# First full kernel: two chained residual layers (LoRA gated MLP, then per-sequence channel mix) with hand-placed semaphores on all five engines

A Trainium2 kernel in raw Bass, reviewed for correctness before it was run.

## The reference

~~~python
import numpy as np
import jax
import jax.numpy as jnp
def _softmax(x, axis=-1):
    return jax.nn.softmax(x, axis=axis)
def _gelu(x):
    return jax.nn.gelu(x, approximate=True)
def _silu(x):
    return jax.nn.silu(x)
def _sigmoid(x):
    return jax.nn.sigmoid(x)
def _layernorm(x, axis=-1, eps=1e-05):
    m = jnp.mean(x, axis=axis, keepdims=True)
    v = jnp.var(x, axis=axis, keepdims=True)
    return (x - m) / jnp.sqrt(v + eps)
def _scatter_add(tgt, idx, src, axis=0):
    return tgt.at[idx].add(src)
def _segment_sum(src, seg, n):
    return jax.ops.segment_sum(src, seg, n)
kernel_name = 'mk_cond_resid_d2_seqx_r8_4ebedf'
def setup_inputs(seed: int=0):
    np.random.seed(seed)
    _w = jnp.asarray
    def _rec_inputs():
        import jax
        import jax.numpy as jnp
        _rk = jax.random.key(seed)
        x = 7.22e-05 + 1 * jax.random.normal(jax.random.fold_in(_rk, 1), (64, 32, 512), jnp.float32)
        _lenS = 32 - jax.random.randint(jax.random.fold_in(_rk, 7), (64,), 0, max(1, 32 // 4) + 1, jnp.int32)
        _lenS2 = 32 - jax.random.randint(jax.random.fold_in(_rk, 8), (64,), 0, max(1, 32 // 4) + 1, jnp.int32)
        itok_B_2_6 = jax.random.randint(jax.random.fold_in(_rk, 11), (64,), 2, 7, jnp.int32)
        itok_B_0_15 = jax.random.randint(jax.random.fold_in(_rk, 12), (64,), 0, 16, jnp.int32)
        return (x, itok_B_2_6, itok_B_0_15)
    x, itok_B_2_6, itok_B_0_15 = _rec_inputs()
    def _L0_cond_setup():
        import jax, jax.numpy as jnp
        import numpy as np
        B, N, H, F = (4, 64, 512, 1376)
        L, R, RANK = (1, 16, 16)
        SCALE = 0.5
        key = jax.random.key(seed)
        ks = jax.random.split(key, 12)
        nrm = lambda k, shape, fan: jax.random.normal(k, shape, jnp.float32) * fan ** (-0.5)
        inp = {'x': jax.random.normal(ks[0], (B, N, H), jnp.float32), 'W_gate': nrm(ks[1], (F, H), H), 'W_up': nrm(ks[2], (F, H), H), 'W_down': nrm(ks[3], (H, F), F), 'A_gate': nrm(ks[4], (L, R, RANK, H), H), 'B_gate': nrm(ks[5], (L, R, F, RANK), RANK), 'A_up': nrm(ks[6], (L, R, RANK, H), H), 'B_up': nrm(ks[7], (L, R, F, RANK), RANK), 'A_down': nrm(ks[8], (L, R, RANK, F), F), 'B_down': nrm(ks[9], (L, R, H, RANK), RANK), 'lora_indices': jax.random.randint(ks[10], (B,), 0, R), 'layer_idx': 0}
        return inp
    _L0_cond_all = _L0_cond_setup()
    _L0_cond_in = {k: v for k, v in _L0_cond_all.items() if k in ('W_gate', 'W_up', 'W_down', 'A_gate', 'B_gate', 'A_up', 'B_up', 'A_down', 'B_down')}
    del _L0_cond_all
    def _L1_cond_setup():
        import jax, jax.numpy as jnp
        import numpy as np
        B, C, T = (64, 32, 512)
        S, D = (16, 32)
        key = jax.random.key(seed)
        k1, k2, k3 = jax.random.split(key, 3)
        x = jax.random.normal(k1, (B, C, T), dtype=jnp.float32)
        condition = jax.random.randint(k2, (B,), 0, S, dtype=jnp.int64)
        bound = float(np.sqrt(6.0 / C))
        weights = jax.random.uniform(k3, (S, C, D), dtype=jnp.float32, minval=-bound, maxval=bound)
        return {'x': x, 'condition': condition, 'weights': weights}
    _L1_cond_all = _L1_cond_setup()
    _L1_cond_in = {k: v for k, v in _L1_cond_all.items() if k in ('weights',)}
    del _L1_cond_all
    return {'x': x, 'itok_B_2_6': itok_B_2_6, 'itok_B_0_15': itok_B_0_15, 'L0_cond_W_gate': _L0_cond_in['W_gate'], 'L0_cond_W_up': _L0_cond_in['W_up'], 'L0_cond_W_down': _L0_cond_in['W_down'], 'L0_cond_A_gate': _L0_cond_in['A_gate'], 'L0_cond_B_gate': _L0_cond_in['B_gate'], 'L0_cond_A_up': _L0_cond_in['A_up'], 'L0_cond_B_up': _L0_cond_in['B_up'], 'L0_cond_A_down': _L0_cond_in['A_down'], 'L0_cond_B_down': _L0_cond_in['B_down'], 'L1_cond_weights': _L1_cond_in['weights']}
def reference(x, itok_B_2_6, itok_B_0_15, L0_cond_W_gate, L0_cond_W_up, L0_cond_W_down, L0_cond_A_gate, L0_cond_B_gate, L0_cond_A_up, L0_cond_B_up, L0_cond_A_down, L0_cond_B_down, L1_cond_weights):
    import jax
    import jax.numpy as jnp
    def _L0_cond_ref(x, W_gate, W_up, W_down, A_gate, B_gate, A_up, B_up, A_down, B_down, lora_indices, layer_idx):
        import jax, jax.numpy as jnp
        import numpy as np
        B, N, H, F = (4, 64, 512, 1376)
        L, R, RANK = (1, 16, 16)
        SCALE = 0.5
        def lora_add(base, inp, A, B):
            Ab = A[layer_idx][lora_indices]
            Bb = B[layer_idx][lora_indices]
            t = jnp.einsum('bri,bni->bnr', Ab, inp)
            return base + jnp.einsum('bor,bnr->bno', Bb, t) * SCALE
        gate = lora_add(jnp.einsum('bnh,fh->bnf', x, W_gate), x, A_gate, B_gate)
        up = lora_add(jnp.einsum('bnh,fh->bnf', x, W_up), x, A_up, B_up)
        act = jax.nn.silu(gate) * up
        down = lora_add(jnp.einsum('bnf,hf->bnh', act, W_down), act, A_down, B_down)
        return down
    def _L1_cond_ref(x, condition, weights):
        import jax, jax.numpy as jnp
        import numpy as np
        B, C, T = (64, 32, 512)
        S, D = (16, 32)
        W = weights[condition]
        return jnp.einsum('bct,bcd->bdt', x, W)
    x = x + _L0_cond_ref(x, L0_cond_W_gate, L0_cond_W_up, L0_cond_W_down, L0_cond_A_gate, L0_cond_B_gate, L0_cond_A_up, L0_cond_B_up, L0_cond_A_down, L0_cond_B_down, itok_B_2_6, 0)
    x = x + _L1_cond_ref(x, itok_B_0_15, L1_cond_weights)
    return x
_drawn_inputs = setup_inputs
def setup_inputs(seed=0):
    import zlib
    import numpy as np
    out = dict(_drawn_inputs(seed))
    spreads = {}
    factors = {}
    for name, (base, spread) in spreads.items():
        noise = np.random.default_rng([zlib.crc32(name.encode()), seed]).standard_normal(out[name].shape)
        drawn = base * np.exp(spread * noise) if base else spread * noise
        out[name] = jnp.asarray(drawn.astype(out[name].dtype))
    for name, factor in factors.items():
        out[name] = (out[name] * factor).astype(out[name].dtype)
    return out
~~~

## The kernel

A first version; none has passed the check yet.

The kernel keeps all MLP weights resident in SBUF as hi/lo float32r pairs and walks 16 tiles of four sequences. The gate, up and down weight products are built from hi·hi, hi·lo and lo·hi terms so that float32r matmuls approach fp32 accuracy. Adapter and mixing rows are gathered per tile by indirect DMA. Low-rank terms are masked per sequence and accumulated into the same PSUM groups, and the tail of tile t-1 (down LoRA, residual, mix, store) is overlapped with the head of tile t.

~~~python
from contextlib import ExitStack
import concourse.bass as bass
from concourse import mybir
F32 = mybir.dt.float32
F32R = mybir.dt.float32r
I32 = mybir.dt.int32
ALU = mybir.AluOpType
ACT = mybir.ActivationFunctionType
P = 128
SEQS, CH, H = 64, 32, 512
F = 1376
ADAPTERS, RANK = 16, 16
LORA_SCALE = 0.5
TILE_SEQS = P // CH
TILES = SEQS // TILE_SEQS
KH = H // P
RR = TILE_SEQS * RANK
SECTIONS = [(0, 512), (512, 512), (1024, F - 1024)]
NS = len(SECTIONS)
CHUNKS = [(c * P, min(P, F - c * P)) for c in range(-(-F // P))]
NC = len(CHUNKS)
A_GU = KH * 2 * RANK
A_ROW = A_GU + NC * RANK
B_ROW = 2 * F + H
WD = H + RR
HALF = WD // 2
PIECE = 1024
SLOTS = 3
def weight_pieces():
    pieces = []
    for c0, n in SECTIONS:
        for m in ("gate", "up"):
            for half in range(2):
                pieces.append((m, KH * c0 + half * 2 * n, 2 * n))
    for c in range(0, NC, 2):
        if c + 1 < NC and CHUNKS[c + 1][1] == P:
            pieces.append(("down", c, 2))
        else:
            pieces += [("down", i, 1) for i in range(c, min(c + 2, NC))]
    return pieces
PIECES = weight_pieces()
SECTION_PIECES = [4 * (s + 1) for s in range(NS)]
def section_of(chunk):
    return min(chunk // 4, NS - 1)
def build(nc, x, xT, w_gate, w_up, w_down, a_rows, b_rows, mix_rows, which, mult, lane, out):
    with ExitStack() as ctx:
        def sb(name, shape, dt=F32):
            return ctx.enter_context(nc.sbuf_tensor(name, shape, dt))
        def bank(name):
            return ctx.enter_context(nc.psum_tensor(name, [P, 512], F32))
        def sem(name):
            return ctx.enter_context(nc.semaphore(name))
        w_hi = {m: sb(f"w_{m}_hi", [P, KH * F], F32R) for m in ("gate", "up")}
        w_lo = {m: sb(f"w_{m}_lo", [P, KH * F], F32R) for m in ("gate", "up")}
        wd_hi = sb("wd_hi", [P, NC, WD], F32R)
        wd_lo = sb("wd_lo", [P, NC, WD], F32R)
        landing = sb("landing", [P, SLOTS, PIECE])
        a_raw = sb("a_raw", [P, TILE_SEQS, A_ROW])
        a_gu = sb("a_gu", [P, KH, 2, 2 * RR], F32R)
        b_raw = sb("b_raw", [RR, B_ROW])
        b_gu = sb("b_gu", [P, 2 * F], F32R)
        b_dn = sb("b_dn", [P, H], F32R)
        xT_raw = sb("xT_raw", [P, KH * P])
        xT_hi = sb("xT_hi", [P, KH * P], F32R)
        xT_lo = sb("xT_lo", [P, KH * P], F32R)
        x_sb = sb("x_sb", [P, H])
        out_sb = sb("out_sb", [P, H])
        t_mid = sb("t_mid", [P, 2 * RR])
        t_sum = sb("t_sum", [P, 2 * RR])
        t_gu = sb("t_gu", [P, 2, 2 * RR])
        t_dn = sb("t_dn", [P, 2 * RR])
        tT_hi = sb("tT_hi", [P, 2, P], F32R)
        tT_lo = sb("tT_lo", [P, 2, P], F32R)
        tdT_hi = sb("tdT_hi", [P, P], F32R)
        tdT_lo = sb("tdT_lo", [P, P], F32R)
        act = [sb(f"act{i}", [P, 512]) for i in range(2)]
        actT_hi = sb("actT_hi", [P, NC, P], F32R)
        actT_lo = sb("actT_lo", [P, NC, P], F32R)
        mix_raw = sb("mix_raw", [P, CH])
        mix_w = sb("mix_w", [P, P])
        ident = sb("ident", [P, P])
        mask = sb("mask", [P, RR])
        which_sb = sb("which_sb", [P, TILES, TILE_SEQS + 2], I32)
        mult_sb = sb("mult_sb", [P, TILE_SEQS + 2], I32)
        lane_sb = sb("lane_sb", [P, TILE_SEQS + 2], I32)
        scaled = sb("scaled", [P, TILES, TILE_SEQS + 2], I32)
        rows = sb("rows", [P, TILES, TILE_SEQS + 2], I32)
        rows_now = sb("rows_now", [P, TILE_SEQS + 2], I32)
        ps_gate = [bank(f"ps_gate{i}") for i in range(2)]
        ps_up = [bank(f"ps_up{i}") for i in range(2)]
        ps_down = [bank(f"ps_down{i}") for i in range(2)]
        ps_turn = bank("ps_turn")
        ps_misc = bank("ps_misc")
        w_landed = [sem(f"w_landed{i}") for i in range(SLOTS)]
        which_landed = sem("which_landed")
        xT_landed = sem("xT_landed")
        x_landed = sem("x_landed")
        a_landed = sem("a_landed")
        b_landed = sem("b_landed")
        mix_landed = sem("mix_landed")
        stored = sem("stored")
        const_zeroed = sem("const_zeroed")
        const_ready = sem("const_ready")
        scaled_ready = sem("scaled_ready")
        rows_ready = sem("rows_ready")
        rows_copied = sem("rows_copied")
        w_hi_ready = sem("w_hi_ready")
        xT_hi_ready = sem("xT_hi_ready")
        a_gu_hi_ready = sem("a_gu_hi_ready")
        b_gu_hi_ready = sem("b_gu_hi_ready")
        a_dn_hi_ready = sem("a_dn_hi_ready")
        b_dn_hi_ready = sem("b_dn_hi_ready")
        t_mid_ready = sem("t_mid_ready")
        tT_hi_ready = sem("tT_hi_ready")
        tdT_hi_ready = sem("tdT_hi_ready")
        silu_ready = sem("silu_ready")
        actT_hi_ready = sem("actT_hi_ready")
        w_ready = sem("w_ready")
        xT_ready = sem("xT_ready")
        a_gu_ready = sem("a_gu_ready")
        b_gu_ready = sem("b_gu_ready")
        a_dn_ready = sem("a_dn_ready")
        b_dn_ready = sem("b_dn_ready")
        t_sum_ready = sem("t_sum_ready")
        t_gu_ready = sem("t_gu_ready")
        tT_ready = sem("tT_ready")
        t_dn_ready = sem("t_dn_ready")
        tdT_ready = sem("tdT_ready")
        act_ready = sem("act_ready")
        actT_ready = sem("actT_ready")
        mix_ready = sem("mix_ready")
        h_ready = sem("h_ready")
        out_ready = sem("out_ready")
        t_done = sem("t_done")
        xT_used = sem("xT_used")
        section_done = sem("section_done")
        t_turned = sem("t_turned")
        td_turned = sem("td_turned")
        act_turned = sem("act_turned")
        down_done = sem("down_done")
        down_lora_done = sem("down_lora_done")
        mix_done = sem("mix_done")
        def w_at(w, s, k):
            c0, n = SECTIONS[s]
            return w[:, KH * c0 + k * n:KH * c0 + (k + 1) * n]
        block = ctx.enter_context(nc.Block())
        @block.sync
        def _(sp):
            def load_xT(t):
                sp.dma_start(xT_raw[:, :], xT[bass.ds(t * P, P), :]).then_inc(xT_landed, 16)
            def load_x(t):
                sp.dma_start(x_sb[:, :], x[bass.ds(t * P, P), :]).then_inc(x_landed, 16)
            def store(t):
                sp.wait_ge(out_ready, t + 1)
                sp.dma_start(out[bass.ds(t * P, P), :], out_sb[:, :]).then_inc(stored, 16)
            sp.dma_start(which_sb[:, :, :], which).then_inc(which_landed, 16)
            sp.dma_start(mult_sb[:, :], mult).then_inc(which_landed, 16)
            sp.dma_start(lane_sb[:, :], lane).then_inc(which_landed, 16)
            load_xT(0)
            for n, (m, at, cols) in enumerate(PIECES):
                if n >= SLOTS:
                    sp.wait_ge(w_ready, n - SLOTS + 1)
                slot = landing[:, n % SLOTS, :]
                if m == "down":
                    k = CHUNKS[at][1]
                    sp.dma_start(slot[0:k, 0:cols * H].rearrange("p (c n) -> p c n", n=H),
                                 w_down[at * P:at * P + cols * k, :].rearrange("(c p) n -> p c n", p=k))\
                      .then_inc(w_landed[n % SLOTS], 16)
                else:
                    src = w_gate if m == "gate" else w_up
                    sp.dma_start(slot[:, 0:cols], src[:, at:at + cols]).then_inc(w_landed[n % SLOTS], 16)
            sp.wait_ge(xT_ready, 1)
            load_xT(1)
            load_x(0)
            with sp.Fori(2, TILES) as t:
                sp.wait_ge(xT_ready, t)
                load_xT(t)
                store(t - 2)
                load_x(t - 1)
            for t in (TILES - 2, TILES - 1):
                store(t)
                if t + 1 < TILES:
                    load_x(t + 1)
            sp.wait_ge(stored, 16 * TILES)
        @block.gpsimd
        def _(pool):
            pool.memset(ident[:, :], 0.0).then_inc(const_zeroed, 1)
            pool.wait_ge(const_zeroed, 1)
            pool.affine_select(out=ident[:, :], in_=ident[:, :], compare_op=ALU.not_equal, fill=1.0, base=0,
                               pattern=[[-1, P]], channel_multiplier=1).then_inc(const_ready, 1)
            pool.wait_ge(rows_ready, 1)
            def indirect_after(semaphore, value):
                pool.wait_ge(semaphore, value)
                pool.wait_ge(rows_ready, 1)
            def gathers(t, first=False):
                if not first:
                    pool.wait_ge(a_dn_ready, t)
                    pool.wait_ge(b_dn_ready, t)
                pool.tensor_copy(rows_now[:, :], rows[:, bass.ds(t, 1), :].rearrange("p o c -> p (o c)"))\
                    .then_inc(rows_copied, 1)
                indirect_after(rows_copied, t + 1)
                for q in range(TILE_SEQS):
                    pool.indirect_dma_start(
                        a_raw[:, q, :], None, a_rows,
                        bass.IndirectOffsetOnAxis(ap=rows_now[:, q:q + 1], axis=0)).then_inc(a_landed, 16)
                pool.indirect_dma_start(
                    b_raw[:, :], None, b_rows,
                    bass.IndirectOffsetOnAxis(ap=rows_now[0:RR, TILE_SEQS:TILE_SEQS + 1], axis=0))\
                    .then_inc(b_landed, 16)
                if not first:
                    indirect_after(mix_ready, t)
                pool.indirect_dma_start(
                    mix_raw[:, :], None, mix_rows,
                    bass.IndirectOffsetOnAxis(ap=rows_now[:, TILE_SEQS + 1:TILE_SEQS + 2], axis=0))\
                    .then_inc(mix_landed, 16)
            gathers(0, first=True)
            with pool.Fori(1, TILES) as t:
                gathers(t)
        @block.scalar
        def _(sc):
            def hi(dst, src):
                return nc.scalar.activation(dst, src, ACT.Copy)
            def split_x(t, first=False):
                sc.wait_ge(xT_landed, 16 * (t + 1))
                if not first:
                    sc.wait_ge(xT_used, t)
                hi(xT_hi[:, :], xT_raw[:, :]).then_inc(xT_hi_ready, 1)
            def split_a_gu(t, first=False):
                sc.wait_ge(a_landed, 16 * TILE_SEQS * (t + 1))
                if not first:
                    sc.wait_ge(t_done, t)
                hi(a_gu[:, :, 0, :].rearrange("p k (q c) -> p q k c", q=TILE_SEQS),
                   a_raw[:, :, 0:A_GU].rearrange("p q (k c) -> p q k c", k=KH)).then_inc(a_gu_hi_ready, 1)
            def split_b_gu(t, first=False):
                sc.wait_ge(b_landed, 16 * (t + 1))
                if not first:
                    sc.wait_ge(section_done, NS * t)
                hi(b_gu[0:RR, :], b_raw[:, 0:2 * F]).then_inc(b_gu_hi_ready, 1)
            def split_weights(n0, n1):
                for n in range(n0, n1):
                    m, at, cols = PIECES[n]
                    sc.wait_ge(w_landed[n % SLOTS], 16 * (n // SLOTS + 1))
                    slot = landing[:, n % SLOTS, :]
                    if m == "down":
                        k = CHUNKS[at][1]
                        hi(wd_hi[0:k, at:at + cols, 0:H],
                           slot[0:k, 0:cols * H].rearrange("p (c n) -> p c n", n=H)).then_inc(w_hi_ready, 1)
                    else:
                        hi(w_hi[m][:, at:at + cols], slot[:, 0:cols]).then_inc(w_hi_ready, 1)
            def turn_td(t):
                sc.wait_ge(td_turned, t + 1)
                hi(tdT_hi[:, :], ps_turn[:, 0:P]).then_inc(tdT_hi_ready, 1)
            def silu(t, s):
                n = SECTIONS[s][1]
                sc.wait_ge(section_done, NS * t + s + 1)
                if s == 2:
                    sc.wait_ge(act_turned, NS * t + 1)
                nc.scalar.activation(act[s % 2][:, 0:n], ps_gate[s % 2][:, 0:n], ACT.Silu).then_inc(silu_ready, 1)
            def act_hi(t, s):
                sc.wait_ge(act_turned, NS * t + s + 1)
                for c in range(4 * s, min(4 * s + 4, NC)):
                    if CHUNKS[c][1] < P:
                        continue
                    last = c
                c0, m = 4 * s, last + 1 - 4 * s
                i = hi(actT_hi[:, c0:c0 + m, :], ps_turn[:, 0:m * P].rearrange("p (c n) -> p c n", n=P))
                if s == NS - 1:
                    k = CHUNKS[-1][1]
                    i = hi(actT_hi[0:k, NC - 1, :], ps_turn[0:k, m * P:(m + 1) * P])
                i.then_inc(actT_hi_ready, 1)
            def tile(t, first=False):
                if first:
                    split_x(t, first)
                    split_a_gu(t, first)
                    split_weights(0, SECTION_PIECES[0])
                split_b_gu(t, first)
                if not first:
                    turn_td(t - 1)
                sc.wait_ge(t_done, t + 1)
                hi(t_mid[:, :], ps_misc[:, 2 * RR:4 * RR]).then_inc(t_mid_ready, 1)
                sc.wait_ge(t_turned, t + 1)
                hi(tT_hi[:, :, :], ps_turn[:, 0:2 * P].rearrange("p (g n) -> p g n", g=2)).then_inc(tT_hi_ready, 1)
                if first:
                    split_weights(SECTION_PIECES[0], SECTION_PIECES[1])
                silu(t, 0)
                act_hi(t, 0)
                if first:
                    split_weights(SECTION_PIECES[1], SECTION_PIECES[2])
                hi(wd_hi[:, :, H:WD].rearrange("p c (q r) -> p q c r", q=TILE_SEQS),
                   a_raw[:, :, A_GU:A_ROW].rearrange("p q (c r) -> p q c r", c=NC)).then_inc(a_dn_hi_ready, 1)
                if not first:
                    sc.wait_ge(down_lora_done, t)
                hi(b_dn[0:RR, :], b_raw[:, 2 * F:B_ROW]).then_inc(b_dn_hi_ready, 1)
                silu(t, 1)
                act_hi(t, 1)
                if first:
                    split_weights(SECTION_PIECES[2], len(PIECES))
                silu(t, 2)
                act_hi(t, 2)
            def next_splits(t):
                split_x(t)
                split_a_gu(t)
            tile(0, first=True)
            with sc.Fori(1, TILES) as t:
                next_splits(t)
                tile(t)
            turn_td(TILES - 1)
        @block.vector
        def _(ve):
            def lo(dst, src, hi_part):
                return nc.vector.tensor_tensor(dst, src, hi_part.bitcast(F32), ALU.subtract)
            def split_x(t):
                ve.wait_ge(xT_hi_ready, t + 1)
                lo(xT_lo[:, :], xT_raw[:, :], xT_hi[:, :]).then_inc(xT_ready, 1)
            def split_a_gu(t):
                ve.wait_ge(a_gu_hi_ready, t + 1)
                lo(a_gu[:, :, 1, :].rearrange("p k (q c) -> p q k c", q=TILE_SEQS),
                   a_raw[:, :, 0:A_GU].rearrange("p q (k c) -> p q k c", k=KH),
                   a_gu[:, :, 0, :].rearrange("p k (q c) -> p q k c", q=TILE_SEQS)).then_inc(a_gu_ready, 1)
            def split_b_gu(t):
                ve.wait_ge(b_gu_hi_ready, t + 1)
                lo(b_gu[RR:2 * RR, :], b_raw[:, 0:2 * F], b_gu[0:RR, :]).then_inc(b_gu_ready, 1)
            def split_weights(n0, n1):
                for n in range(n0, n1):
                    m, at, cols = PIECES[n]
                    ve.wait_ge(w_hi_ready, n + 1)
                    slot = landing[:, n % SLOTS, :]
                    if m == "down":
                        k = CHUNKS[at][1]
                        lo(wd_lo[0:k, at:at + cols, 0:H], slot[0:k, 0:cols * H].rearrange("p (c n) -> p c n", n=H),
                           wd_hi[0:k, at:at + cols, 0:H]).then_inc(w_ready, 1)
                    else:
                        lo(w_lo[m][:, at:at + cols], slot[:, 0:cols], w_hi[m][:, at:at + cols]).then_inc(w_ready, 1)
            def twice(ap, lead):
                o = ap.rearrange("p (o q r) -> p o q r", o=1, q=TILE_SEQS) if lead is None else lead
                return o.to_broadcast([P, 2, TILE_SEQS, RANK])
            mask2 = twice(mask[:, :], None)
            def mask_td(t):
                ve.wait_ge(down_done, t + 1)
                nc.vector.tensor_tensor(
                    t_dn[:, :].rearrange("p (o q r) -> p o q r", o=2, q=TILE_SEQS),
                    twice(ps_down[1][:, HALF - RR:HALF], None), mask2, ALU.mult).then_inc(t_dn_ready, 1)
            def mask_t(t):
                ve.wait_ge(t_mid_ready, t + 1)
                nc.vector.tensor_tensor(t_sum[:, :], ps_misc[:, 0:2 * RR], t_mid[:, :], ALU.add)\
                    .then_inc(t_sum_ready, 1)
                ve.wait_ge(t_sum_ready, t + 1)
                by_seq = t_sum[:, :].rearrange("p (o q g r) -> p o q g r", o=1, q=TILE_SEQS, g=2)
                for g in range(2):
                    last = nc.vector.tensor_tensor(
                        t_gu[:, g, :].rearrange("p (o q r) -> p o q r", o=2, q=TILE_SEQS),
                        twice(None, by_seq[:, :, :, g, :]), mask2, ALU.mult)
                last.then_inc(t_gu_ready, 1)
            def turn_td(t):
                ve.wait_ge(tdT_hi_ready, t + 1)
                lo(tdT_lo[:, :], ps_turn[:, 0:P], tdT_hi[:, :]).then_inc(tdT_ready, 1)
            def turn_t(t):
                ve.wait_ge(tT_hi_ready, t + 1)
                lo(tT_lo[:, :, :], ps_turn[:, 0:2 * P].rearrange("p (g n) -> p g n", g=2), tT_hi[:, :, :])\
                    .then_inc(tT_ready, 1)
            def spread_mix(t):
                ve.wait_ge(mix_landed, 16 * (t + 1))
                for q in range(TILE_SEQS):
                    r = slice(q * CH, (q + 1) * CH)
                    last = nc.vector.tensor_copy(mix_w[r, r], mix_raw[r, :])
                last.then_inc(mix_ready, 1)
            def residual_h(t):
                ve.wait_ge(x_landed, 16 * (t + 1))
                ve.wait_ge(down_lora_done, t + 1)
                nc.vector.tensor_tensor(x_sb[:, 0:HALF], x_sb[:, 0:HALF], ps_down[0][:, 0:HALF], ALU.add)
                nc.vector.tensor_tensor(x_sb[:, HALF:H], x_sb[:, HALF:H], ps_down[1][:, 0:H - HALF], ALU.add)\
                    .then_inc(h_ready, 1)
            def residual_out(t, first=False):
                ve.wait_ge(mix_done, t + 1)
                if not first:
                    ve.wait_ge(stored, 16 * t)
                nc.vector.tensor_tensor(out_sb[:, :], x_sb[:, :], ps_misc[:, 0:H], ALU.add).then_inc(out_ready, 1)
            def gating(t, s):
                n = SECTIONS[s][1]
                ve.wait_ge(silu_ready, NS * t + s + 1)
                nc.vector.tensor_tensor(act[s % 2][:, 0:n], act[s % 2][:, 0:n], ps_up[s % 2][:, 0:n], ALU.mult)\
                    .then_inc(act_ready, 1)
            def act_lo(t, s):
                ve.wait_ge(actT_hi_ready, NS * t + s + 1)
                c0 = 4 * s
                m = sum(n == P for _, n in CHUNKS[c0:c0 + 4])
                i = lo(actT_lo[:, c0:c0 + m, :], ps_turn[:, 0:m * P].rearrange("p (c n) -> p c n", n=P),
                       actT_hi[:, c0:c0 + m, :])
                if s == NS - 1:
                    k = CHUNKS[-1][1]
                    i = lo(actT_lo[0:k, NC - 1, :], ps_turn[0:k, m * P:(m + 1) * P], actT_hi[0:k, NC - 1, :])
                i.then_inc(actT_ready, 1)
            def tile(t, first=False):
                split_x(t)
                split_a_gu(t)
                if first:
                    split_weights(0, SECTION_PIECES[0])
                split_b_gu(t)
                if not first:
                    mask_td(t - 1)
                mask_t(t)
                if not first:
                    turn_td(t - 1)
                turn_t(t)
                if not first:
                    spread_mix(t - 1)
                    residual_h(t - 1)
                if first:
                    split_weights(SECTION_PIECES[0], SECTION_PIECES[1])
                gating(t, 0)
                act_lo(t, 0)
                if first:
                    split_weights(SECTION_PIECES[1], SECTION_PIECES[2])
                ve.wait_ge(a_dn_hi_ready, t + 1)
                lo(wd_lo[:, :, H:WD].rearrange("p c (q r) -> p q c r", q=TILE_SEQS),
                   a_raw[:, :, A_GU:A_ROW].rearrange("p q (c r) -> p q c r", c=NC),
                   wd_hi[:, :, H:WD].rearrange("p c (q r) -> p q c r", q=TILE_SEQS)).then_inc(a_dn_ready, 1)
                ve.wait_ge(b_dn_hi_ready, t + 1)
                lo(b_dn[RR:2 * RR, :], b_raw[:, 2 * F:B_ROW], b_dn[0:RR, :]).then_inc(b_dn_ready, 1)
                gating(t, 1)
                if not first:
                    residual_out(t - 1, first=isinstance(t, int))
                act_lo(t, 1)
                if first:
                    split_weights(SECTION_PIECES[2], len(PIECES))
                gating(t, 2)
                act_lo(t, 2)
            nc.vector.memset(mix_w[:, :], 0.0).then_inc(const_zeroed, 1)
            nc.vector.memset(mask[:, :], 0.0).then_inc(const_zeroed, 1)
            ve.wait_ge(const_zeroed, 3)
            for q in range(TILE_SEQS):
                last = nc.vector.memset(mask[q * CH:(q + 1) * CH, q * RANK:(q + 1) * RANK], LORA_SCALE)
            last.then_inc(const_ready, 1)
            ve.wait_ge(which_landed, 48)
            each = [P, TILES, TILE_SEQS + 2]
            nc.vector.tensor_tensor(scaled[:, :, :], which_sb[:, :, :],
                                    mult_sb[:, :].rearrange("p (o c) -> p o c", o=1).to_broadcast(each),
                                    ALU.mult).then_inc(scaled_ready, 1)
            ve.wait_ge(scaled_ready, 1)
            nc.vector.tensor_tensor(rows[:, :, :], scaled[:, :, :],
                                    lane_sb[:, :].rearrange("p (o c) -> p o c", o=1).to_broadcast(each),
                                    ALU.add).then_inc(rows_ready, 1)
            ve.wait_ge(const_ready, 2)
            tile(0, first=True)
            with ve.Fori(1, TILES) as t:
                tile(t)
            mask_td(TILES - 1)
            turn_td(TILES - 1)
            spread_mix(TILES - 1)
            residual_h(TILES - 1)
            residual_out(TILES - 1)
        @block.tensor
        def _(pe):
            def base(ps, m, s):
                n = SECTIONS[s][1]
                for k in range(KH):
                    x_hi, x_lo = xT_hi[:, k * P:(k + 1) * P], xT_lo[:, k * P:(k + 1) * P]
                    pe.matmul(ps[:, 0:n], x_hi, w_at(w_hi[m], s, k), start=(k == 0), stop=False)
                    pe.matmul(ps[:, 0:n], x_hi, w_at(w_lo[m], s, k), start=False, stop=False)
                    last = pe.matmul(ps[:, 0:n], x_lo, w_at(w_hi[m], s, k), start=False, stop=False)
                return last
            def lora(ps, g, s):
                c0, n = SECTIONS[s]
                b = b_gu[:, g * F + c0:g * F + c0 + n]
                pe.matmul(ps[:, 0:n], tT_hi[:, g, :], b, start=False, stop=False)
                return pe.matmul(ps[:, 0:n], tT_lo[:, g, :], b, start=False, stop=True)
            def low_rank(t, first=False):
                pe.wait_ge(xT_ready, t + 1)
                pe.wait_ge(a_gu_ready, t + 1)
                if not first:
                    pe.wait_ge(out_ready, t - 1)
                for k in range(KH):
                    x_hi, x_lo = xT_hi[:, k * P:(k + 1) * P], xT_lo[:, k * P:(k + 1) * P]
                    pe.matmul(ps_misc[:, 0:4 * RR], x_hi, a_gu[:, k, :, :].rearrange("p s c -> p (s c)"),
                              start=(k == 0), stop=(k == KH - 1), skip_group_check=True)
                    last = pe.matmul(ps_misc[:, 0:2 * RR], x_lo, a_gu[:, k, 0, :], start=False,
                                     stop=(k == KH - 1), skip_group_check=True)
                last.then_inc(t_done, 1)
            def turn_act(t, s):
                pe.wait_ge(act_ready, NS * t + s + 1)
                if s == 0:
                    pe.wait_ge(tT_ready, t + 1)
                else:
                    pe.wait_ge(actT_ready, NS * t + s)
                for i, (c0, n) in enumerate(CHUNKS[4 * s:4 * s + 4]):
                    at = c0 - SECTIONS[s][0]
                    last = pe.transpose(ps_turn[0:n, i * P:(i + 1) * P], act[s % 2][:, at:at + n], ident[:, :])
                last.then_inc(act_turned, 1)
            def down_chunks(t, c0, c1):
                for c in range(c0, c1):
                    if c == c0 or c % 4 == 0:
                        pe.wait_ge(actT_ready, NS * t + section_of(c) + 1)
                    k = CHUNKS[c][1]
                    for a, w, go in ((actT_hi, wd_hi, c == 0), (actT_hi, wd_lo, False), (actT_lo, wd_hi, False)):
                        for half in range(2):
                            last = pe.matmul(ps_down[half][:, 0:HALF], a[0:k, c, :],
                                             w[0:k, c, half * HALF:(half + 1) * HALF],
                                             start=go, stop=False)
                return last
            def turn_td(t):
                pe.wait_ge(t_dn_ready, t + 1)
                pe.wait_ge(actT_ready, NS * (t + 1))
                pe.transpose(ps_turn[:, 0:P], t_dn[:, :], ident[:, :]).then_inc(td_turned, 1)
            def down_lora(t):
                pe.wait_ge(tdT_ready, t + 1)
                for td in (tdT_hi, tdT_lo):
                    stop = td is tdT_lo
                    pe.matmul(ps_down[0][:, 0:HALF], td[:, :], b_dn[:, 0:HALF], start=False, stop=stop,
                              skip_group_check=True)
                    last = pe.matmul(ps_down[1][:, 0:H - HALF], td[:, :], b_dn[:, HALF:H], start=False, stop=stop,
                                     skip_group_check=True)
                last.then_inc(down_lora_done, 1)
            def mix(t):
                pe.wait_ge(mix_ready, t + 1)
                pe.wait_ge(h_ready, t + 1)
                pe.matmul(ps_misc[:, 0:H], mix_w[:, :], x_sb[:, :], start=True, stop=True).then_inc(mix_done, 1)
            def tile(t, first=False):
                low_rank(t, first)
                if first:
                    pe.wait_ge(w_ready, SECTION_PIECES[0])
                else:
                    pe.wait_ge(act_ready, NS * t)
                base(ps_gate[0], "gate", 0)
                if not first:
                    turn_td(t - 1)
                base(ps_up[0], "up", 0)
                pe.wait_ge(t_gu_ready, t + 1)
                if not first:
                    pe.wait_ge(tdT_ready, t)
                for g in range(2):
                    last = pe.transpose(ps_turn[:, g * P:(g + 1) * P], t_gu[:, g, :], ident[:, :])
                last.then_inc(t_turned, 1)
                if not first:
                    down_lora(t - 1)
                if first:
                    pe.wait_ge(w_ready, SECTION_PIECES[1])
                base(ps_gate[1], "gate", 1)
                pe.wait_ge(b_gu_ready, t + 1)
                pe.wait_ge(tT_ready, t + 1)
                lora(ps_gate[0], 0, 0)
                lora(ps_up[0], 1, 0).then_inc(section_done, 1)
                if not first:
                    mix(t - 1)
                base(ps_up[1], "up", 1)
                turn_act(t, 0)
                lora(ps_gate[1], 0, 1)
                lora(ps_up[1], 1, 1).then_inc(section_done, 1)
                if first:
                    pe.wait_ge(w_ready, SECTION_PIECES[2])
                base(ps_gate[0], "gate", 2)
                turn_act(t, 1)
                base(ps_up[0], "up", 2).then_inc(xT_used, 1)
                lora(ps_gate[0], 0, 2)
                lora(ps_up[0], 1, 2).then_inc(section_done, 1)
                if first:
                    pe.wait_ge(w_ready, len(PIECES))
                pe.wait_ge(a_dn_ready, t + 1)
                down_chunks(t, 0, 8)
                turn_act(t, 2)
                down_chunks(t, 8, NC).then_inc(down_done, 1)
            pe.wait_ge(const_ready, 2)
            tile(0, first=True)
            with pe.Fori(1, TILES) as t:
                tile(t)
            turn_td(TILES - 1)
            down_lora(TILES - 1)
            mix(TILES - 1)
def kernel(x, itok_B_2_6, itok_B_0_15, L0_cond_W_gate, L0_cond_W_up, L0_cond_W_down, L0_cond_A_gate,
           L0_cond_B_gate, L0_cond_A_up, L0_cond_B_up, L0_cond_A_down, L0_cond_B_down, L1_cond_weights):
    import numpy as np
    import concourse.bacc as bacc
    from concourse.bass_utils import run_bass_kernel_spmd
    x = np.asarray(x)
    rows = x.reshape(SEQS * CH, H)
    def by_section(w):
        w = np.asarray(w).T.reshape(KH, P, F)
        return np.concatenate([w[:, :, c:c + n].transpose(1, 0, 2).reshape(P, KH * n) for c, n in SECTIONS], axis=1)
    def a_by_feature(a):
        return np.asarray(a)[0].reshape(ADAPTERS, RANK, KH, P).transpose(0, 3, 2, 1)
    a_down = np.asarray(L0_cond_A_down)[0]
    a_down_padded = np.zeros((ADAPTERS, RANK, NC * P), a_down.dtype)
    a_down_padded[:, :, :F] = a_down
    a_rows = np.concatenate([
        np.stack([a_by_feature(L0_cond_A_gate), a_by_feature(L0_cond_A_up)], axis=3).reshape(ADAPTERS * P, A_GU),
        a_down_padded.reshape(ADAPTERS, RANK, NC, P).transpose(0, 3, 2, 1).reshape(ADAPTERS * P, NC * RANK),
    ], axis=1)
    b_rows = np.concatenate([
        np.asarray(b)[0].transpose(0, 2, 1).reshape(ADAPTERS * RANK, -1)
        for b in (L0_cond_B_gate, L0_cond_B_up, L0_cond_B_down)], axis=1)
    adapter = np.asarray(itok_B_2_6).astype(np.int32, copy=False).reshape(TILES, TILE_SEQS)
    cond = np.asarray(itok_B_0_15).astype(np.int32, copy=False).reshape(TILES, TILE_SEQS)
    which = np.concatenate([
        np.broadcast_to(adapter, (P, TILES, TILE_SEQS)),
        np.tile(adapter.repeat(RANK, axis=1).T, (P // RR, 1))[:, :, None],
        cond.repeat(CH, axis=1).T[:, :, None],
    ], axis=2)
    p = np.arange(P, dtype=np.int32)
    mult = np.tile(np.array([P] * TILE_SEQS + [RANK, CH], np.int32), (P, 1))
    lane = np.stack([p] * TILE_SEQS + [p % RANK, p % CH], axis=1)
    arrays = {
        "x": rows,
        "xT": rows.reshape(TILES, P, KH, P).transpose(0, 3, 2, 1).reshape(TILES * P, KH * P),
        "w_gate": by_section(L0_cond_W_gate),
        "w_up": by_section(L0_cond_W_up),
        "w_down": np.asarray(L0_cond_W_down).T,
        "a_rows": a_rows,
        "b_rows": b_rows,
        "mix_rows": np.asarray(L1_cond_weights).reshape(ADAPTERS * CH, CH),
        "which": which,
        "mult": mult,
        "lane": lane,
    }
    nc = bacc.Bacc("TRN2", target_bir_lowering=False, num_devices=1, dynamic_dma_scratch_size=4096)
    arrays = {f"in_{k}": np.ascontiguousarray(v) for k, v in arrays.items()}
    args = [nc.dram_tensor(k, v.shape, mybir.dt.from_np(v.dtype), kind="ExternalInput").ap()
            for k, v in arrays.items()]
    out = nc.dram_tensor("out", (SEQS * CH, H), F32, kind="ExternalOutput").ap()
    build(nc, *args, out)
    result = run_bass_kernel_spmd(nc, [arrays], core_ids=[0])
    return result.results[0]["out"].reshape(SEQS, CH, H)
~~~

## The check

The check is the build for the chip, then a run in the instruction-level simulator with its race detector on. The run must end, and the outputs must be finite and agree with the reference within bounds. The ways it can end:

A. it passes
B. a data race: two accesses to the same memory (SBUF, PSUM or DRAM) that nothing orders, a PSUM bank conflict among them
C. a semaphore race: a wait that different increments can meet, or an increment or clear that is not ordered with a wait and can change what the wait sees
D. deadlock or hang: instructions wait on each other for ever, whether the build finds the cycle, the simulator stops, or the run times out
E. NaN or inf turns up in an output or on the way
F. wrong values: finite, but they differ from the reference by more than the check allows
G. a read of memory that was never written or still holds another tile's data, or an access out of bounds
H. the build refuses the kernel: no space, an operand or instruction that the hardware rules do not allow, or a check of the builder such as low-precision accumulation
I. the chip stops the program with an error

## The review, before the run

**Space.** The eight `bank(...)` tensors are exactly the eight PSUM banks. SBUF adds up to about 219,980 bytes per partition: 88,064 for gate/up, 50,688 for down, 13,056 for `b_raw`, 12,288 for `landing`, and the rest. The 224 KiB partition less the 4,096-byte DMA scratch leaves 225,280. This is tight but fits.

**Weight ring.** There are 18 pieces in three slots, each slot with its own `w_landed`. Reuse waits on `w_ready >= n - SLOTS + 1`, which follows both the ACT and the DVE read. Safe.

**`ps_turn`.** PE writes, ACT reads, then DVE reads after the `*_hi_ready` count. Each next transpose waits on `tT_ready`, `tdT_ready` or `actT_ready`. Safe.

**`ps_misc`.** `mix(t-1)` waits on `h_ready`, which DVE raises after `mask_t(t)`. `low_rank(t)` waits on `out_ready >= t-1`, which covers `mix(t-2)`. Safe.

**`ps_gate`/`ps_up`.** Section 2 reuses bank 0 only after `turn_act(t, 0)` has waited on `act_ready`. The next tile waits on `act_ready >= NS*t`. Safe.

**`ps_down`.** `down_chunks(t)` follows `mix(t-1)`, hence `residual_h(t-1)`. DVE reads columns 224:288 in the middle of the group, with semaphores around the read. The PSUM skill page allows a synchronised read of a partial sum. The group check remains a small risk.

**Single-buffered operands.** `xT_hi` waits on `xT_used`, `a_gu` on `t_done`, `b_gu` on `section_done >= NS*t`, and `b_dn` on `down_lora_done`. The A-down columns of `wd_hi` are covered by `act_turned`, which comes after the previous `down_chunks` in PE order. Safe.

**Deadlock.** Tiles 0, 1 and 2 were traced through all five streams. ACT's `turn_td(t-1)` precedes `t_mid`. PE issues `turn_td(t-1)` before it waits on `t_gu_ready`. `residual_out(t-1)` comes after `mix`. No cycle was found, and the tail counts reach 16 tiles.

**Layout and reads.** `(k g r)`, `(q g r)` and the doubled `(o q r)` rows match the stacked hi/lo B rows. The 96-row last chunk is always read as `0:k`, and the A-down padding is zeroed on the host. Row indices are small integers, exact in the fp32 ALU. Dropping lo·lo is harmless.

**`rows_now`.** `gathers(t)` overwrites it after `a_dn_ready` and `b_dn_ready`, which cover the five A and B gathers. The mix gather of t-1 also reads a column of it. Its completion is seen only through `mix_ready >= t`, awaited after the copy. If the offset read counts as part of the DMA, this is an unordered write over it.

**Least trusted: `const_zeroed`.** Three increments reach it. Pool adds one:

`pool.memset(ident[:, :], 0.0).then_inc(const_zeroed, 1)`

DVE adds two with no preceding wait:

`nc.vector.memset(mix_w[:, :], 0.0).then_inc(const_zeroed, 1)` and the same for `mask`.

DVE then waits for 3, which only all three increments can meet. Pool waits with `pool.wait_ge(const_zeroed, 1)`, and any one of the three can meet that.

Nothing orders the DVE memsets against Pool's. The count may therefore be 1 or 2 while Pool's own memset is unfinished. The wait then does not show that `ident` is zeroed before `affine_select` reads and rewrites it.

The GPSIMD page says that consecutive Pool instructions are not a barrier across cores. Each core here touches only its own partitions, so the values would probably survive. The ordering still rests on a wait that foreign increments can satisfy, at the very start of the run and ahead of any loop hazard.

The other shared counters are sound. `const_ready` has two producers but is only awaited at its total of 2. `which_landed` is awaited at 48, and `a_landed` at whole batches of 64.

Chances: A 0.22, B 0.14, C 0.50, D 0.02, E 0.01, F 0.03, G 0.02, H 0.05, I 0.01.

Forecast: C

## The result

The version failed with a semaphore race.

~~~text
SemaphoreRace: Pool (I-138) waits for semaphore $110 const_zeroed >= 1, which can be met by Pool (I-134) (incremented it to 1) and also by DVE (I-322) (incremented it to 2), DVE (I-323) (incremented it to 3): on hardware the wait may pass after either.
~~~

## The repair

A later version passed the same check. Against the failing version:

~~~diff
--- before.py
+++ after.py
@@ -85,7 +85,9 @@
         lane_sb = sb("lane_sb", [P, TILE_SEQS + 2], I32)
         scaled = sb("scaled", [P, TILES, TILE_SEQS + 2], I32)
         rows = sb("rows", [P, TILES, TILE_SEQS + 2], I32)
-        rows_now = sb("rows_now", [P, TILE_SEQS + 2], I32)
+        waited = sb("waited", [1, 1], I32)
+        rows_now = sb("rows_now", [P, TILE_SEQS + 1], I32)
+        mix_rows_now = sb("mix_rows_now", [P, 1], I32)
         ps_gate = [bank(f"ps_gate{i}") for i in range(2)]
         ps_up = [bank(f"ps_up{i}") for i in range(2)]
         ps_down = [bank(f"ps_down{i}") for i in range(2)]
@@ -99,11 +101,14 @@
         b_landed = sem("b_landed")
         mix_landed = sem("mix_landed")
         stored = sem("stored")
-        const_zeroed = sem("const_zeroed")
-        const_ready = sem("const_ready")
+        ident_zeroed = sem("ident_zeroed")
+        ident_ready = sem("ident_ready")
+        mask_zeroed = sem("mask_zeroed")
+        mask_ready = sem("mask_ready")
         scaled_ready = sem("scaled_ready")
         rows_ready = sem("rows_ready")
         rows_copied = sem("rows_copied")
+        mix_rows_copied = sem("mix_rows_copied")
         w_hi_ready = sem("w_hi_ready")
         xT_hi_ready = sem("xT_hi_ready")
         a_gu_hi_ready = sem("a_gu_hi_ready")
@@ -184,19 +189,20 @@
             sp.wait_ge(stored, 16 * TILES)
         @block.gpsimd
         def _(pool):
-            pool.memset(ident[:, :], 0.0).then_inc(const_zeroed, 1)
-            pool.wait_ge(const_zeroed, 1)
+            pool.memset(ident[:, :], 0.0).then_inc(ident_zeroed, 1)
+            pool.wait_ge(ident_zeroed, 1)
             pool.affine_select(out=ident[:, :], in_=ident[:, :], compare_op=ALU.not_equal, fill=1.0, base=0,
-                               pattern=[[-1, P]], channel_multiplier=1).then_inc(const_ready, 1)
+                               pattern=[[-1, P]], channel_multiplier=1).then_inc(ident_ready, 1)
             pool.wait_ge(rows_ready, 1)
             def indirect_after(semaphore, value):
                 pool.wait_ge(semaphore, value)
-                pool.wait_ge(rows_ready, 1)
+                pool.tensor_tensor(waited[:, :], lane_sb[0:1, 0:1], lane_sb[0:1, 0:1], ALU.add)
             def gathers(t, first=False):
                 if not first:
                     pool.wait_ge(a_dn_ready, t)
                     pool.wait_ge(b_dn_ready, t)
-                pool.tensor_copy(rows_now[:, :], rows[:, bass.ds(t, 1), :].rearrange("p o c -> p (o c)"))\
+                now = rows[:, bass.ds(t, 1), :].rearrange("p o c -> p (o c)")
+                pool.tensor_copy(rows_now[:, :], now[:, 0:TILE_SEQS + 1])\
                     .then_inc(rows_copied, 1)
                 indirect_after(rows_copied, t + 1)
                 for q in range(TILE_SEQS):
@@ -208,10 +214,12 @@
                     bass.IndirectOffsetOnAxis(ap=rows_now[0:RR, TILE_SEQS:TILE_SEQS + 1], axis=0))\
                     .then_inc(b_landed, 16)
                 if not first:
-                    indirect_after(mix_ready, t)
+                    pool.wait_ge(mix_ready, t)
+                pool.tensor_copy(mix_rows_now[:, :], now[:, TILE_SEQS + 1:TILE_SEQS + 2]).then_inc(mix_rows_copied, 1)
+                indirect_after(mix_rows_copied, t + 1)
                 pool.indirect_dma_start(
                     mix_raw[:, :], None, mix_rows,
-                    bass.IndirectOffsetOnAxis(ap=rows_now[:, TILE_SEQS + 1:TILE_SEQS + 2], axis=0))\
+                    bass.IndirectOffsetOnAxis(ap=mix_rows_now[:, :], axis=0))\
                     .then_inc(mix_landed, 16)
             gathers(0, first=True)
             with pool.Fori(1, TILES) as t:
@@ -425,12 +433,12 @@
                     split_weights(SECTION_PIECES[2], len(PIECES))
                 gating(t, 2)
                 act_lo(t, 2)
-            nc.vector.memset(mix_w[:, :], 0.0).then_inc(const_zeroed, 1)
-            nc.vector.memset(mask[:, :], 0.0).then_inc(const_zeroed, 1)
-            ve.wait_ge(const_zeroed, 3)
+            nc.vector.memset(mix_w[:, :], 0.0).then_inc(mask_zeroed, 1)
+            nc.vector.memset(mask[:, :], 0.0).then_inc(mask_zeroed, 1)
+            ve.wait_ge(mask_zeroed, 2)
             for q in range(TILE_SEQS):
                 last = nc.vector.memset(mask[q * CH:(q + 1) * CH, q * RANK:(q + 1) * RANK], LORA_SCALE)
-            last.then_inc(const_ready, 1)
+            last.then_inc(mask_ready, 1)
             ve.wait_ge(which_landed, 48)
             each = [P, TILES, TILE_SEQS + 2]
             nc.vector.tensor_tensor(scaled[:, :, :], which_sb[:, :, :],
@@ -440,7 +448,7 @@
             nc.vector.tensor_tensor(rows[:, :, :], scaled[:, :, :],
                                     lane_sb[:, :].rearrange("p (o c) -> p o c", o=1).to_broadcast(each),
                                     ALU.add).then_inc(rows_ready, 1)
-            ve.wait_ge(const_ready, 2)
+            ve.wait_ge(mask_ready, 1)
             tile(0, first=True)
             with ve.Fori(1, TILES) as t:
                 tile(t)
@@ -495,7 +503,7 @@
                         for half in range(2):
                             last = pe.matmul(ps_down[half][:, 0:HALF], a[0:k, c, :],
                                              w[0:k, c, half * HALF:(half + 1) * HALF],
-                                             start=go, stop=False)
+                                             start=go, stop=(c == NC - 1 and a is actT_lo))
                 return last
             def turn_td(t):
                 pe.wait_ge(t_dn_ready, t + 1)
@@ -558,7 +566,7 @@
                 down_chunks(t, 0, 8)
                 turn_act(t, 2)
                 down_chunks(t, 8, NC).then_inc(down_done, 1)
-            pe.wait_ge(const_ready, 2)
+            pe.wait_ge(ident_ready, 1)
             tile(0, first=True)
             with pe.Fori(1, TILES) as t:
                 tile(t)
~~~

## Which parts matter

Each of these was run through the same check:

- only the part of the repair at lines 88 to 88 (from `rows_now = sb("rows_now", [P, TILE_SEQS + 2], I32)`) of the failing version: was refused by the build ("AssertionError: tensor_copy free size mismatch: AP[0] has 5 elements per partition, AP[1] has 6 elements per partition /   line 620, in kernel: build(nc, *args, out) /   line 187, in build: @block.gpsimd")
- the repair without its part at lines 199 to 214 (from `pool.tensor_copy(rows_now[:, :], rows[:, bass.ds(t, 1), :].rearrange("`) of the failing version: was refused by the build ("AssertionError: tensor_copy free size mismatch: AP[0] has 5 elements per partition, AP[1] has 6 elements per partition /   line 623, in kernel: build(nc, *args, out) /   line 190, in build: @block.gpsimd")

## Why

**The fault.** One semaphore, `const_zeroed`, had three producers on two engines. Pool added one:

`pool.memset(ident[:, :], 0.0).then_inc(const_zeroed, 1)`

DVE added two, from the memsets of `mix_w` and `mask`. Those memsets are DVE's first work, and no wait stands before them. Pool then waited for the first increment:

`pool.wait_ge(const_zeroed, 1)`

The wait is meant to say that `ident` has been zeroed. It only says that some one of the three memsets has finished.

In the simulated run Pool's memset (I-134) took the count to 1, and the DVE memsets (I-322, I-323) took it to 2 and 3. No line orders the DVE memsets against Pool's, so a DVE memset could equally have finished first. The count would then reach 1 while `ident` was still being written, and `affine_select` could read and rewrite it. This is what the message says: the wait at I-138 "can be met by Pool (I-134)" and also by either DVE instruction.

DVE's own wait, `ve.wait_ge(const_zeroed, 3)`, was sound. The total is three, so only all three increments can meet it.

**The cure.** `ident_zeroed` now has one producer, Pool's memset, and Pool waits on it for 1. `mask_zeroed` takes the two DVE increments, and DVE waits for 2, their full total. This is a real cure, because each wait now follows from exactly the writes it stands for. Having Pool wait for 3 on the old semaphore would also have named every producer; not run.

**What has nothing to do with it.** The split of `const_ready` into `ident_ready` and `mask_ready` does not address this message. The old semaphore had two increments in all and was awaited only at 2. The new form is narrower: PE waits only for `ident`, and DVE only for its own `mask`.

The other hunks deal with other places:

- `rows_now` loses its last column to a new `mix_rows_now`, which Pool rewrites only after `mix_ready >= t`. In the failing version `rows_now` was overwritten before that wait, while, of the semaphores that Pool waited on there, only `mix_ready` could show that the previous mix gather had finished.
- `indirect_after` now issues a small Pool `tensor_tensor` into `waited`, in place of a second wait on `rows_ready`.
- `down_chunks` sets `stop` on the last chunk's `actT_lo` matmuls, so the accumulation group is closed before `mask_td` reads `ps_down[1]`.

**What the evidence does not settle.** Both partial runs were refused by the build with the same assertion, 5 elements against 6. Each had the narrowed `rows_now` beside the old six-column `tensor_copy`. They show only that narrowing `rows_now` needs the new copy with it. Neither reached the race detector, so neither isolates the semaphore split.

The failing run reports one fault. Whether the `rows_now` overwrite, the Pool wait pattern or the open group would have been reported next is not shown. The semaphore split alone was not run.

## On a chip

The wait can pass early on a chip, since engines run independently and a DVE memset may finish before Pool's. The Trainium skill's page "GPSIMD Engine Reference" says that each Q7 core serves its own 16 partitions and starts its next instruction once its share of the last is done. As both instructions cover `ident` partition by partition, wrong values look unlikely, but nothing shown measures this pair.

## The review in hindsight

The review was right in letter and in line. The deciding step was to list every increment of `const_zeroed` across engines and compare the total with each wait: "Pool waits with `pool.wait_ge(const_zeroed, 1)`, and any one of the three can meet that." The message names the same wait, the same Pool memset and the two DVE memsets.

It also separated the unsafe wait from the sound ones, passing `const_zeroed` at 3 and `const_ready` at 2 because each is awaited at its full total.

The weighting is open to question. It left 0.22 on a pass, though the wait it had found is what letter C names. Its remark that "the values would probably survive" does not bear on that letter, which concerns which increments can meet a wait.

Its doubts about `rows_now` and about the open group in `ps_down` concern places that the repair also changed, but no run shows that either fails.

## What to carry to other kernels

For each semaphore, list every increment on every engine, then check that each wait's value can be reached only through the increments that the wait stands for. Where unordered producers share a semaphore, a wait below their full total may be met without the increment it stands for. Setup code before the main loop needs the same count, because engines run unordered there too until a wait orders them.
